# A change to a kernel

A Trainium2 kernel in Tile. Each change is traced through the code before it is run; then its result is given, and at the end why.

## The inputs

The reference program's inputs, by name, type and shape:

~~~text
x: float32 [8, 512, 256]
ctx_768: float32 [8, 512, 192]
g_xattn: float32 [1]
g_ffn: float32 [1]
L0_xattn_Wq: float32 [256, 256]
L0_xattn_bq: float32 [256]
L0_xattn_Wk: float32 [192, 256]
L0_xattn_bk: float32 [256]
L0_xattn_Wv: float32 [192, 256]
L0_xattn_bv: float32 [256]
L0_xattn_Wo: float32 [256, 256]
L0_xattn_bo: float32 [256]
L0_ffn_gate_weight: float32 [8, 256]
L0_ffn_w1: float32 [8, 1024, 256]
L0_ffn_b1: float32 [8, 1024]
L0_ffn_w2: float32 [8, 256, 1024]
L0_ffn_b2: float32 [8, 256]
~~~

## The kernel

This version passes the check below. Parts that the changes do not touch are left out, as marked.

~~~python
from contextlib import ExitStack
import numpy as np
import concourse.bass as bass
import concourse.tile as tile
from concourse import mybir
from concourse._compat import with_exitstack
from concourse.masks import make_identity
F32 = mybir.dt.float32
F32R = mybir.dt.float32r
I32 = mybir.dt.int32
AF = mybir.ActivationFunctionType
ALU = mybir.AluOpType
AX = mybir.AxisListType
PSUM = bass.MemoryType.PSUM
DRAM = bass.MemoryType.DRAM
B, S, D, CK = 8, 512, 256, 192
NH, DH = 16, 16
E, H = 8, 1024
P = 128
NT = B * S
NTT = NT // P
KTH = 4 * 256 * 6
SCALE = DH ** -0.5
CLAMP = 10000.0
NG = 2
CAP = 1792
def f32(ap):
    return ap.bitcast(F32)
@with_exitstack
def gated_block(ctx, tc, x, ctxT, gx, gf, Wq, bq, Wk, bk, Wv, bv, Wo, bo, gwT, w1T, b1T, w2T, b2, tri, before, total, inside, out):
    nc = tc.nc
    pe, act, dve, pool, sp = nc.tensor, nc.scalar, nc.vector, nc.gpsimd, nc.sync
    ar = ctx.enter_context(tc.tile_pool(name="ar", bufs=1))
    drp = ctx.enter_context(tc.tile_pool(name="drp", bufs=1, space=DRAM))
    dr2 = ctx.enter_context(tc.tile_pool(name="dr2", bufs=2, space=DRAM))
    ps_s = ctx.enter_context(tc.tile_pool(name="ps_s", bufs=3, space=PSUM))
    ps_x = ctx.enter_context(tc.tile_pool(name="ps_x", bufs=4, space=PSUM))
    ps_o = ctx.enter_context(tc.tile_pool(name="ps_o", bufs=1, space=PSUM))
    def ctile(shape, dt, name):
        return ar.tile(shape, dt, name=name, tag=name)
    NB = 3
    qs = [ctile([P, 8, S], F32R, f"qs{i}") for i in range(NB)]
    ks = [ctile([P, 4, S], F32R, f"ks{i}") for i in range(NB)]
    vs = [ctile([P, 4, NH, 32], F32, f"vs{i}") for i in range(2)]
    mxall = ctile([P, 2 * B, 32], F32, "mxall")
    ident = ctile([P, P], F32, "ident")
    make_identity(nc, ident)
    ones = ctile([P, P], F32, "ones")
    pool.memset(ones, 1.0)
    logits = ctile([P, NTT, E], F32, "logits")
# ... lines 51 to 56 stand in the diff
    xld = drp.tile([P, 2, NT], F32, name="xld")
    def split_w(raw, shape, name):
        hi, lo = ctile(shape, F32R, name + "h"), ctile(shape, F32R, name + "l")
        dve.tensor_copy(hi, raw)
        dve.tensor_tensor(lo, raw, f32(hi), ALU.subtract)
        return hi, lo
    def load_w(src, name):
        raw = ar.tile([P, 2, D], F32, name=name + "r", tag="wraw", bufs=2)
        act.dma_start(raw, src.rearrange("(c p) n -> p c n", p=P))
        return split_w(raw, [P, 2, D], name)
    def load_kv(src, name):
        raw = ar.tile([P, 2, D], F32, name=name + "r", tag="wraw", bufs=2)
        act.dma_start(raw[:, 0, :], src[0:P])
        act.dma_start(raw[0:64, 1, :], src[P:CK])
        act.dma_start(raw[64:P, 1, :], src[P:CK])
        hi, lo = split_w(raw, [P, 2, D], name)
        dve.memset(f32(lo)[64:P, 1, :], 0.0)
        return hi, lo
    def layernorm(src, name, eng=None):
        st = ar.tile([P, 4, 6], F32, name="st" + name, tag="st", bufs=2)
        mv = ar.tile([P, 4, 2], F32, name="mv" + name, tag="mv", bufs=2)
        for t in range(4):
            dve.bn_stats(st[:, t, :], src[:, t, :])
        for t in range(4):
            dve.bn_aggr(mv[:, t, :], st[:, t, :])
        v = ar.tile([P, 4], F32, name="v" + name, tag="v", bufs=2)
        r = ar.tile([P, 4], F32, name="r" + name, tag="r", bufs=2)
        u = ar.tile([P, 4], F32, name="u" + name, tag="u", bufs=2)
        nm = ar.tile([P, 4], F32, name="nm" + name, tag="nm", bufs=2)
        dve.tensor_scalar(v, mv[:, :, 1], 1e-5, None, ALU.add)
        sh = ar.tile([P, 4], I32, name="sh" + name, tag="sh", bufs=2)
        dve.tensor_scalar(sh, v.bitcast(I32), 1, None, ALU.logical_shift_right)
# ... lines 89 to 96 stand in the diff
        eng.tensor_scalar(nm, nm, -1.0, None, ALU.mult)
        xn = ar.tile([P, 4, D], F32, name="xn" + name, tag="xn")
        for t in range(4):
            act.activation(xn[:, t, :], src[:, t, :], AF.Identity, bias=nm[:, t : t + 1], scale=r[:, t : t + 1])
        return xn
    def transposed(xn, name, pst=ps_x, ptag="x"):
        hi = ar.tile([P, 2, S], F32R, name="h" + name, tag="xth")
        lo = ar.tile([P, 2, S], F32R, name="l" + name, tag="xtl")
        for c in range(2):
            pt = pst.tile([P, S], F32, name=f"pt{name}{c}", tag=ptag)
            for t in range(4):
                pe.transpose(pt[:, t * P : (t + 1) * P], xn[:, t, c * P : (c + 1) * P], ident)
            act.copy(hi[:, c, :], pt)
            dve.tensor_tensor(lo[:, c, :], pt, f32(hi[:, c, :]), ALU.subtract)
            yield
        return hi, lo
    FS, TS = 4, 1
    def iter_load(b):
        for _ in range(4):
            yield
        load(b)
    xbs, qds, kds, ods, raws, x2s = {}, {}, {}, {}, {}, {}
    def load(b):
        xb = xbs[b] = ar.tile([P, 4, D], F32, name=f"x{b}", tag="x", bufs=4)
        sp.dma_start(xb, x[b].rearrange("(t p) d -> p t d", p=P))
        c0 = ar.tile([P, S], F32, name=f"c0{b}", tag="c0")
        c1 = ar.tile([P, S], F32, name=f"c1{b}", tag="c1")
        sp.dma_start(c0, ctxT[b, 0:P])
        sp.dma_start(c1[0:64], ctxT[b, P:CK])
        sp.dma_start(c1[64:P], ctxT[b, P:CK])
        raws[b] = c0, c1
    def front(b):
        xb = xbs[b]
        c0, c1 = raws[b]
        c0h = ar.tile([P, S], F32R, name=f"c0h{b}", tag="c0h")
        c0l = ar.tile([P, S], F32R, name=f"c0l{b}", tag="c0l")
        c1x = ar.tile([P, S], F32R, name=f"c1x{b}", tag="c1x")
        xn = layernorm(xb, f"a{b}")
        pool.tensor_copy(c0h, c0)
        pool.tensor_tensor(c0l, c0, f32(c0h), ALU.subtract)
        pool.tensor_copy(c1x, c1)
        pool.tensor_tensor(c1x[64:P], c1[64:P], f32(c1x[64:P]), ALU.subtract)
        yield
        yield
        xth, xtl = yield from transposed(xn, f"xt{b}")
        qd = qds[b] = dr2.tile([2, 4, 2, 3, 16, S], F32, name=f"qd{b}", tag="qd")
        kd = kds[b] = dr2.tile([2, 4, 2, 3, 16, S], F32, name=f"kd{b}", tag="kd")
        for m in range(2):
# ... lines 145 to 147 left out
            for terms, bias, d, pieces, nm in ((kt, bks, kd, (0, 0, 1), "k"), (qt, bqs, qd, (0, 1, 0), "q")):
# ... lines 149 to 151 left out
                hl = ar.tile([P, 2, S], F32R, name=f"{nm}hl{b}{m}", tag=nm + "hl")
# ... lines 153 to 157 left out
        for _ in range(FS):
            yield
        vt = vs[b % 2]
        for t2 in range(2):
            pv = ps_x.tile([P, 2, D], F32, name=f"pv{b}{t2}", tag="x")
            for tt in range(2):
                ts_ = slice((2 * t2 + tt) * P, (2 * t2 + tt + 1) * P)
# ... lines 165 to 184 left out
    def maxima(g):
# ... lines 186 to 192 left out
        if hd == 7:
            pt = ps_x.tile([32, P], F32, name=f"pmt{h}", tag="x")
            pe.transpose(pt, mx, ident)
            mh = ar.tile([32, P], F32R, name=f"mh{h}", tag="mh")
            ml = ar.tile([32, P], F32R, name=f"ml{h}", tag="ml")
# ... lines 198 to 206 left out
    prs, pos, last = {}, {}, {}
    def scores(g):
        h, par, kt = g // 8, g // 4 % 2, g % 4
        q, k = qs[h % NB], ks[h % NB]
        pr = prs[g] = ar.tile([P, 4, S], F32, name=f"pr{g}", tag="pr", bufs=3)
        for i in range(4):
            pss = ps_s.tile([P, S], F32, name=f"pss{g}_{i}", tag="s")
# ... lines 214 to 234 left out
    def tail(b):
        pst, ptag = (ps_s, "s") if b == B - 1 else (ps_x, "x")
        xb, od = xbs[b], ods[b]
        eng = dve if b == B - 1 else pool
        sm = ar.tile([P, 64], F32, name=f"sm{b}", tag="sm", bufs=2)
# ... lines 240 to 243 left out
        oc = ar.tile([P, 2, S], F32, name=f"oc{b}", tag="oc")
        rc = ar.tile([P, 2, S], F32, name=f"rc{b}", tag="rc")
        for c in range(2):
            sp.dma_start(oc[:, c, :], od[c, :, :, 0:16, :].rearrange("i par d n -> (i par) d n"))
        for c in range(2):
            last["rc"] = sp.dma_start(rc[:, c, :], rd[c].rearrange("m (o n) -> m o n", o=1).broadcast_to([8, 16, S]))
# ... lines 250 to 252 left out
        for t in range(4):
            eng.tensor_tensor(xb[:, t, :], xb[:, t, :], tgbo, ALU.add)
        oh = ar.tile([P, 2, S], F32R, name=f"oh{b}", tag="oh")
        for c in range(2):
            eng.tensor_tensor(oc[:, c, :], oc[:, c, :], rc[:, c, :], ALU.mult)
            act.copy(oh[:, c, :], oc[:, c, :])
        ol = ar.tile([P, 2, S], F32R, name=f"ol{b}", tag="rc")
        for c in range(2):
            eng.tensor_tensor(ol[:, c, :], oc[:, c, :], f32(oh[:, c, :]), ALU.subtract)
        yield
        yield
        for t2 in range(2):
            pp = pst.tile([P, 2, D], F32, name=f"pp{b}{t2}", tag=ptag)
            for tt in range(2):
                ts_ = slice((2 * t2 + tt) * P, (2 * t2 + tt + 1) * P)
                terms = [(l[:, c, ts_], w[:, c, :]) for c in range(2) for l, w in ((oh, woh), (oh, wol), (ol, woh))]
                for i, (l, w) in enumerate(terms):
                    pe.matmul(pp[:, tt, :], l, w, start=i == 0, stop=i == len(terms) - 1)
            dve.scalar_tensor_tensor(
                xb[:, 2 * t2 : 2 * t2 + 2, :], pp, tg[:, 0:1], xb[:, 2 * t2 : 2 * t2 + 2, :], ALU.mult, ALU.add
            )
            yield
        if b < B // 2:
            sp.dma_start(x1d[b * S : (b + 1) * S].rearrange("(t p) d -> p t d", p=P), xb)
        xn2 = layernorm(xb, f"f{b}", eng)
        sp.dma_start(xn2d[b * S : (b + 1) * S].rearrange("(t p) d -> p t d", p=P), xn2)
        yield
        yield
        yield
        x2h, x2l = yield from transposed(xn2, f"x2{b}", pst, ptag)
        sp.dma_start(xhd[:, :, b * S : (b + 1) * S], f32(x2h))
        sp.dma_start(xld[:, :, b * S : (b + 1) * S], f32(x2l))
        x2s[b] = x2h, x2l
        yield
        pg = pst.tile([P, 4, E], F32, name=f"pg{b}", tag=ptag)
        for t in range(4):
            ts_ = slice(t * P, (t + 1) * P)
            terms = [(l[:, c, ts_], w[:, c, :]) for c in range(2) for l, w in ((x2h, gwh), (x2h, gwl), (x2l, gwh))]
            for i, (l, w) in enumerate(terms):
                pe.matmul(pg[:, t, :], l, w, start=i == 0, stop=i == len(terms) - 1)
        dve.tensor_copy(logits[:, 4 * b : 4 * b + 4, :], pg)
# ... lines 294 to 300 stand in the diff
        w2 = w2s[e] = ar.tile([P, 8, S], F32R, name=f"w2{e}", tag=f"qs{o}").rearrange("p (a b) (c d) -> p a (b c) d", a=2, d=D)
        b2s[e] = ar.tile([P, D], F32, name=f"b2{e}", tag="b2", bufs=2)
        sp.dma_start(b2s[e], b2[e : e + 1].broadcast_to([P, D]))
        for i in range(4):
            c, hs = i // 2, slice(i % 2 * 512, i % 2 * 512 + 512)
            raw = ar.tile([P, 2, D], F32, name=f"r1{e}{i}", tag="wraw", bufs=2).rearrange("p a d -> p (a d)")
# ... lines 307 to 312 stand in the diff
            raw = ar.tile([P, 2, D], F32, name=f"r2{e}{i}", tag="wraw", bufs=2)
# ... lines 314 to 319 stand in the diff
    def ffn(e, name, xh, xl, store, early=False):
        w1h, w1l, w2 = w1hs[e], w1ls[e], w2s[e]
        yps, ytag = (ps_x, "x") if e == 0 else (ps_s, "s")
        ys = [yps.tile([P, 2, D], F32, name=f"y{name}{i}", tag=ytag) for i in range(2)]
        for hc in range(8):
            hs = slice(hc * P, (hc + 1) * P)
            ph = ps_x.tile([P, S], F32, name=f"ph{name}{hc}", tag="x")
            terms = [(w[:, c, hs], xt[:, c, :]) for c in range(2) for w, xt in ((w1h, xh), (w1l, xh), (w1h, xl))]
            for i, (w, xt) in enumerate(terms):
                pe.matmul(ph, w, xt, start=i == 0, stop=i == len(terms) - 1)
            k = hcount[0] % 3
            hcount[0] += 1
            hf = ar.tile([P, S], F32, name=f"hf{name}{hc}", tag=HF[k])
            hh = ar.tile([P, S], F32R, name=f"hh{name}{hc}", tag=HH[k])
            hl = ar.tile([P, S], F32R, name=f"hl{name}{hc}", tag=HL[k])
# ... lines 335 to 341 stand in the diff
                for i, (h, a) in enumerate(((hh, 0), (hh, 1), (hl, 0))):
                    pe.matmul(y, h[:, tts], w2[:, a, hc, :], start=hc == 0 and i == 0 and tt % 2 == 0, stop=hc == 7 and i == 2 and tt % 2 == 1)
            yield
        ysb = ar.tile([P, 4, D], F32, name=f"ysb{name}", tag=("qhl", "khl")[ycount[0] % 2])
        ycount[0] += 1
        for i in range(2):
            part = ysb[:, 2 * i : 2 * i + 2, :]
            b2x = b2s[e].rearrange("p (o d) -> p o d", o=1).broadcast_to([P, 2, D])
            if early:
                act.copy(part, ys[i])
                pool.tensor_tensor(part, part, b2x, ALU.add)
            else:
                dve.tensor_tensor(part, ys[i], b2x, ALU.add)
        store(ysb)
    ycount = [0]
    dve.memset(f32(qs[0])[0:100], 0.0)
    dve.memset(f32(ks[0])[96:100], 1.0)
    load(0)
    sp.dma_start(b1s, b1T)
    sp.dma_start(graw[:, 0:1], gx.rearrange("(o e) -> o e", o=1).broadcast_to([P, 1]))
    sp.dma_start(graw[:, 1:2], gf.rearrange("(o e) -> o e", o=1).broadcast_to([P, 1]))
    act.activation(tg, graw, AF.Tanh)
    wkh, wkl = load_kv(Wk, "wk")
    wqh, wql = load_w(Wq, "wq")
    bqs, bks = ctile([P, 2], F32, "bqs"), ctile([P, 2], F32, "bks")
    act.dma_start(bqs, bq.rearrange("(c p) -> p c", p=P))
    act.dma_start(bks, bk.rearrange("(c p) -> p c", p=P))
    bvb, tgbo = ctile([P, D], F32, "bvb"), ctile([P, D], F32, "tgbo")
    wvh, wvl = load_kv(Wv, "wv")
    f0 = front(0)
    for _ in range(8):
        next(f0)
    pool.dma_start(bvb, bv.rearrange("(o d) -> o d", o=1).broadcast_to([P, D]))
    pool.dma_start(tgbo, bo.rearrange("(o d) -> o d", o=1).broadcast_to([P, D]))
# ... lines 376 to 381 left out
    for _ in f0:
        pass
    woh, wol = load_w(Wo, "wo")
    graw_w = ctile([P, 2, E], F32, "gwr")
    act.dma_start(graw_w, gwT.rearrange("(c p) e -> p c e", p=P))
    gwh, gwl = split_w(graw_w, [P, 2, E], "gw")
    pool.tensor_scalar(tgbo, tgbo, tg[:, 0:1], None, ALU.mult)
# ... lines 389 to 391 left out
    NR = 16 * B
    fronts = {16 * b - 24 - FS: b for b in range(1, B)}
    tails = {16 * b + 16 + TS: b for b in range(B)}
    running = []
    for g in range(-LEAD - FS, NR + 40):
        if g in fronts:
            b = fronts[g]
            running.append(front(b))
            if b + 1 < B:
                running.append(iter_load(b + 1))
        if g in tails:
            running.append(tail(tails[g]))
        if 0 <= g + LEAD < NR:
            maxima(g + LEAD)
        if 0 <= g < NR:
            scores(g)
        if 1 <= g < NR + 1:
            values(g - 1)
        if g >= 0 and g % 8 == 0 and g // 8 + 2 < 2 * B:
            stack(g // 8 + 2)
        if g == NR - 15:
            running.append(load_expert(0))
        for it in list(running):
            if next(it, 1) == 1:
                running.remove(it)
    assert not running
# ... lines 418 to 427 stand in the diff
    before_s = ar.tile([P, 2, D], F32, name="before", tag="wqh")
    for dst, src in ((tri_s, tri), (before_s, before), (total_s, total), (inside_s, inside)):
        sp.dma_start(dst, src)
    cmp_ = gates.rearrange("p t e -> p (t e)")
    def below(name, n):
        for j in range(n):
            dve.tensor_scalar(cmp_, lflat, f[:, j : j + 1].bitcast(F32), 0.0, ALU.is_lt, ALU.add, accum_out=cnt[:, j : j + 1])
# ... lines 435 to 458 stand in the diff
    tot = ctile([P, 2], F32, "tot")
    dve.tensor_copy(tot, pn)
    pr_ = ps_s.tile([P, NTT * E + NG * E], F32, name="prank", tag="s")
    rank, npg = pr_[:, 0 : NTT * E], pr_[:, NTT * E :]
    totb = [tot[:, i : i + 1].broadcast_to([P, P]) for i in range(2)]
    pe.matmul(rank, tri_s, kflat, start=True, stop=False)
    pe.matmul(rank, totb[0], before_s[:, 0, :], start=False, stop=False)
    pe.matmul(rank, totb[1], before_s[:, 1, :], start=False, stop=True)
    pe.matmul(npg, totb[0], total_s[:, 0, :], start=True, stop=False)
    pe.matmul(npg, totb[1], total_s[:, 1, :], start=False, stop=True)
    nk = ctile([P, NG * E], F32, "nk")
    dve.tensor_copy(nk, npg)
    place = ctile([P, NTT, E], I32, "place")
    fetch = ctile([P, NTT, E], I32, "fetch")
    v4 = "p (a g e) -> p a g e"
    dve.tensor_tensor(
        pa.rearrange(v4, g=NG, e=E),
        inside_s.rearrange("p (a g o) -> p a g o", g=NG, o=1).broadcast_to([P, NTT // NG, NG, E]),
        nk.rearrange("p (o g e) -> p o g e", o=1, g=NG).broadcast_to([P, NTT // NG, NG, E]),
        ALU.add,
    )
    dve.tensor_tensor(pa, pa, rank, ALU.subtract)
    dve.tensor_tensor(pb, rank, pa, ALU.subtract)
    dve.tensor_tensor(pb, pb, kflat, ALU.mult)
    dve.tensor_tensor(place.rearrange("p t e -> p (t e)"), pa, pb, ALU.add)
# ... lines 484 to 491 stand in the diff
        with tc.issue_after(last["rc"].ins):
            sp.dma_start(rows[i], xn2d[i * 2 * S : (i + 1) * 2 * S].rearrange("(u t p) d -> p u t d", p=P, u=2))
    accl = ar.tile([P, 8, S], F32, name="accl", tag="qs0").rearrange("p a (b d) -> p (a b) d", d=D)
    with tc.issue_after(last["rc"].ins):
        sp.dma_start(accl, x1d.rearrange("(t p) d -> p t d", p=P))
    def acc(t):
        return accl[:, t, :] if t < NTT // 2 else xbs[t // 4][:, t % 4, :]
    xcd = {(e, g): drp.tile([NT // NG, D], F32, name=f"xc{e}{g}") for e in range(1, E) for g in range(NG)}
    ycd = {(e, g): drp.tile([CAP, D], F32, name=f"yc{e}{g}") for e in range(1, E) for g in range(NG)}
# ... lines 501 to 514 stand in the diff
            sp.dma_start(yg, y0d[t2 * 2 * P : (t2 + 1) * 2 * P].rearrange("(t p) d -> p t d", p=P))
# ... lines 516 to 532 stand in the diff
        for g in range(NG):
            blocks += [(g, k + i) for i in range(min(4, NBK - k))]
    NTL = len(blocks) // 4
    def runs(j):
        r = []
        for i, (g, k) in enumerate(blocks[4 * j : 4 * j + 4]):
            if r and r[-1][0] == g:
                r[-1][2] += 1
            else:
                r.append([g, k, 1, i])
        return r
    def dview(t, k, n):
        return t[k * P : (k + n) * P].rearrange("(t p) d -> p t d", p=P)
    xcount = [0]
    def prepare(e, j):
        n = xcount[0] % 2
        xcount[0] += 1
        xc = ar.tile([P, 4, D], F32, name=f"xg{e}{j}", tag=("xn", "oc")[n])
        for g, k, m, i in runs(j):
            sp.dma_start(xc[:, i : i + m, :], dview(xcd[e, g], k, m))
        hi = ar.tile([P, 2, S], F32R, name=f"xgh{e}{j}", tag=("oh", "xth")[n])
        lo = ar.tile([P, 2, S], F32R, name=f"xgl{e}{j}", tag=("rc", "xtl")[n])
        for c in range(2):
            pt = ps_o.tile([P, S], F32, name=f"ptg{e}{j}{c}", tag="o")
            for t in range(4):
                pe.transpose(pt[:, t * P : (t + 1) * P], xc[:, t, c * P : (c + 1) * P], ident)
# ... lines 559 to 564 stand in the diff
    xq = ar.tile([P, 8, S], F32R, name="xq", tag="qs2").rearrange("p (i h c) n -> p i h c n", i=2, h=2)
    wload = None
    NE = 6
    for u in range(B):
        us = slice(u * S, (u + 1) * S)
        if u < 6:
            xh, xl = xq[:, u % 2, 0], xq[:, u % 2, 1]
        elif u == 6:
            xh = ar.tile([P, 2, S], F32R, name="x6h", tag="oh")
            xl = ar.tile([P, 2, S], F32R, name="x6l", tag="rc")
        else:
            xh, xl = x2s[u]
        if u < 7:
            sp.dma_start(f32(xh), xhd[:, :, us])
            sp.dma_start(f32(xl), xld[:, :, us])
        if u == 6:
            wload = load_expert(1)
        for hc, _ in enumerate(ffn(0, f"0_{u}_", xh, xl, lambda ysb: sp.dma_start(dview(y0d, 4 * u, 4), ysb), u < NE)):
            if wload and next(wload, 1) == 1:
                wload = None
            if u == B - 1 and hc == 3:
                nxt = prepare(1, 0)
    for e in range(1, E):
        todo = []
        if e == 1:
            todo += [(gather, 0, t2) for t2 in range(NTT // 2)]
        if e + 2 < E:
            todo += [(scatter, e + 2, t) for t in range(NTT)]
        wload = load_expert(e + 1) if e + 1 < E else None
        gdone = 0
        for j in range(NTL):
            xh, xl = nxt
            def store(ysb):
                for g, k, m, i in runs(j):
                    sp.dma_start(dview(ycd[e, g], k, m), ysb[:, i : i + m, :])
            for hc, _ in enumerate(ffn(e, f"{e}_{j}_", xh, xl, store)):
                if hc == 3 and (j + 1 < NTL or e + 1 < E):
# ... lines 602 to 618 stand in the diff
    a = {k: np.asarray(v) for k, v in inputs.items()}
    arrays = {
        "x": a["x"],
        "ctxT": a["ctx_768"].transpose(0, 2, 1),
        "gx": a["g_xattn"],
        "gf": a["g_ffn"],
        "Wq": a["L0_xattn_Wq"],
        "bq": a["L0_xattn_bq"],
        "Wk": a["L0_xattn_Wk"],
        "bk": a["L0_xattn_bk"],
        "Wv": a["L0_xattn_Wv"],
        "bv": a["L0_xattn_bv"],
        "Wo": a["L0_xattn_Wo"],
        "bo": a["L0_xattn_bo"],
        "gwT": a["L0_ffn_gate_weight"].T,
        "w1T": a["L0_ffn_w1"].transpose(0, 2, 1),
        "b1T": a["L0_ffn_b1"].reshape(E, H // P, P).transpose(2, 0, 1),
        "w2T": a["L0_ffn_w2"].transpose(0, 2, 1),
        "b2": a["L0_ffn_b2"],
    }
    t, n = np.arange(NTT * E) // E, np.arange(NTT * E) % E
    same = (n[:, None] == n[None, :]) & (t[:, None] % NG == t[None, :] % NG)
# ... lines 641 to 643 left out
    arrays["total"] = same[:, : NG * E].astype(np.float32).reshape(2, P, -1).transpose(1, 0, 2)
    arrays["inside"] = (np.arange(NTT)[None, :] // NG * P + p[:, None]).astype(np.float32)
    arrays = {k: np.ascontiguousarray(v) for k, v in arrays.items()}
    nc = bacc.Bacc("TRN2", target_bir_lowering=False, num_devices=1)
    args = [nc.dram_tensor(n, v.shape, mybir.dt.from_np(v.dtype), kind="ExternalInput").ap() for n, v in arrays.items()]
    args.append(nc.dram_tensor("out", (B, S, D), F32, kind="ExternalOutput").ap())
    with tile.TileContext(nc, schedule_with_timeline_sim=True) as tc:
        gated_block(tc, *args)
    r = run_bass_kernel_spmd(nc, [arrays], core_ids=[0])
    return r.results[0]["out"]
~~~

## The check

Each version is built for the chip and then run in the instruction-level simulator with its race detector on. The run must end, and the outputs must be finite and agree with the reference within bounds. A version can fail by a data race, a semaphore race, a deadlock, NaN or inf, wrong values, a read of memory that it has not written, or a refusal by the build. The simulator fills memory that was never written with NaN and refuses most reads of bytes that still belong to an earlier tile. Tile gives a tile its slot at its first write; tiles of one tag take their slots in the order in which the code first writes them, while other ready work may be reordered; a deadlock over slots is found when the kernel is built.

## Change 1, to the kernel above

~~~diff
--- before.py
+++ after.py
@@ -51,6 +51,7 @@
     b1s = ctile([P, E, H // P], F32, "b1s")
     tg = ctile([P, 2], F32, "tg")
     graw = ctile([P, 2], F32, "graw")
+    sq = ctile([P, E, 8], F32, "sq")
     x1d = drp.tile([NT // 2, D], F32, name="x1d")
     xn2d = drp.tile([NT, D], F32, name="xn2d")
     xhd = drp.tile([P, 2, NT], F32, name="xhd")
@@ -89,8 +90,8 @@
         dve.tensor_scalar(r.bitcast(I32), sh, -1.0, 1597463007.0, ALU.mult, ALU.add)
         eng = eng or pool
         for _ in range(3):
-            eng.tensor_tensor(u, r, r, ALU.mult)
-            eng.tensor_tensor(u, u, v, ALU.mult)
+            eng.tensor_tensor(u, r, v, ALU.mult)
+            eng.tensor_tensor(u, u, r, ALU.mult)
             eng.tensor_scalar(u, u, -0.5, 1.5, ALU.mult, ALU.add)
             eng.tensor_tensor(r, r, u, ALU.mult)
         eng.tensor_tensor(nm, mv[:, :, 0], r, ALU.mult)
@@ -294,7 +295,7 @@
         yield
     w1hs, w1ls, w2s, b2s = {}, {}, {}, {}
     def load_expert(e):
-        eng = dve if e == 1 else pool
+        eng = pool if e == 0 else dve
         o = 1 + e % 2
         w1h = w1hs[e] = ar.tile([P, 4, S], F32R, name=f"w1h{e}", tag=f"ks{o}").rearrange("p (c h) n -> p c (h n)", c=2)
         w1l = w1ls[e] = ar.tile([P, 4, S], F32R, name=f"w1l{e}", tag=f"vs{o - 1}").rearrange("p (c h) n -> p c (h n)", c=2)
@@ -307,6 +308,7 @@
             sp.dma_start(raw, w1T[e, c * P : (c + 1) * P, hs])
             eng.tensor_copy(w1h[:, c, hs], raw)
             eng.tensor_tensor(w1l[:, c, hs], raw, f32(w1h[:, c, hs]), ALU.subtract)
+            act.activation(raw, raw, AF.Square, accum_out=sq[:, e, i : i + 1])
             yield
         for i in range(4):
             cs = slice(2 * i, 2 * i + 2)
@@ -314,6 +316,7 @@
             sp.dma_start(raw, w2T[e].rearrange("(c p) d -> p c d", p=P)[:, cs])
             eng.tensor_copy(w2[:, 0, cs], raw)
             eng.tensor_tensor(w2[:, 1, cs], raw, f32(w2[:, 0, cs]), ALU.subtract)
+            act.activation(raw, raw, AF.Square, accum_out=sq[:, e, 4 + i : 5 + i])
             yield
     HF, HH, HL = ("c0", "c1", "wkh"), ("c0h", "c0l", "wkl"), ("c1x", "wvh", "wvl")
     hcount = [0]
@@ -335,7 +338,7 @@
             with tc.issue_after(last["exp"].ins):
                 act.activation(hf, ph, AF.Gelu_apprx_tanh, bias=b1s[:, e, hc : hc + 1])
             act.copy(hh, hf)
-            (pool if early else dve).tensor_tensor(hl, hf, f32(hh), ALU.subtract)
+            last["hl"] = (pool if early else dve).tensor_tensor(hl, hf, f32(hh), ALU.subtract)
             for tt in range(4):
                 tts = slice(tt * P, (tt + 1) * P)
                 y = ys[tt // 2][:, tt % 2, :]
@@ -418,10 +421,15 @@
     lflat = logits.rearrange("p t e -> p (t e)")
     gates = ar.tile([P, D], F32, name="gates", tag="tgbo").rearrange("p (t e) -> p t e", e=E)
     kp = ar.tile([P, 2, D], F32, name="kp", tag="wql")
-    keep, pa = kp[:, 0, :].rearrange("p (t e) -> p t e", e=E), kp[:, 1, :]
+    pa = kp[:, 1, :]
     pb = ar.tile([P, D], F32, name="pb", tag="bvb")
     cnt, one = ctile([P, 4], F32, "cnt"), ctile([P, 4], F32, "one")
-    T, xm, inc, f = (ctile([P, n], I32, nm) for nm, n in (("T", 1), ("xm", 1), ("inc", 1), ("f", 3)))
+    txif = ctile([P, 6], I32, "txif")
+    T, xm, inc, f = (txif[:, i : i + n] for i, n in ((0, 1), (1, 1), (2, 1), (3, 3)))
+    good = ar.tile([P, 16], F32, name="good", tag="mh")
+    bad = ar.tile([P, 1], I32, name="bad", tag="ml")
+    b2m = ar.tile([P, E * D // P], F32, name="b2m", tag="sm", bufs=2)
+    sp.dma_start(b2m, b2.rearrange("e (a n) -> (e a) n", n=E * D // P))
     tri_s, total_s, inside_s = (
         ctile(sh, F32, n) for sh, n in (([P, P], "tri"), ([P, 2, NG * E], "total"), ([P, NTT], "inside"))
     )
@@ -435,24 +443,26 @@
         pc = ps_s.tile([P, 3], F32, name=name, tag="s")
         pe.matmul(pc[:, 0:n], ones, cnt[:, 0:n], start=True, stop=True)
         return pc[:, 0:n]
-    dve.memset(f, 0)
-    pc = below("pcs", 1)
-    dve.tensor_scalar(one[:, 0:1], pc, KTH - 0.5, None, ALU.is_lt)
-    dve.tensor_scalar(inc, one[:, 0:1], 1.0, -1.0, ALU.mult, ALU.add)
-    dve.tensor_scalar(xm, inc, -2147483648, None, ALU.bitwise_or)
-    dve.tensor_scalar(T, inc, -1, -2147483648, ALU.bitwise_xor, ALU.bitwise_and)
-    bits = [(b, 2) for b in range(29, 0, -2)] + [(0, 1)]
-    for bit, n in bits:
-        m = 2**n - 1
-        for j in range(m):
-            dve.scalar_tensor_tensor(f[:, j : j + 1], T, (j + 1) << bit, xm, ALU.bitwise_or, ALU.bitwise_xor)
-        pc = below(f"pc{bit}", m)
-        dve.tensor_scalar(one[:, 0:m], pc, KTH - 0.5, 0.0, ALU.is_lt, ALU.add, accum_out=cnt[:, 3:4])
-        dve.tensor_scalar(inc, cnt[:, 3:4], float(1 << bit), None, ALU.mult)
-        dve.tensor_tensor(T, T, inc, ALU.bitwise_or)
-    dve.tensor_tensor(f[:, 0:1], T, xm, ALU.bitwise_xor)
-    kflat = keep.rearrange("p t e -> p (t e)")
-    dve.tensor_scalar(kflat, lflat, f[:, 0:1].bitcast(F32), None, ALU.is_ge)
+    def threshold(tag, kflat):
+        dve.memset(f, 0)
+        pc = below(f"pcs{tag}", 1)
+        dve.tensor_scalar(one[:, 0:1], pc, KTH - 0.5, None, ALU.is_lt)
+        dve.tensor_scalar(inc, one[:, 0:1], 1.0, -1.0, ALU.mult, ALU.add)
+        dve.tensor_scalar(xm, inc, -2147483648, None, ALU.bitwise_or)
+        dve.tensor_scalar(T, inc, -1, -2147483648, ALU.bitwise_xor, ALU.bitwise_and)
+        bits = [(b, 2) for b in range(29, 0, -2)] + [(0, 1)]
+        for bit, n in bits:
+            m = 2**n - 1
+            for j in range(m):
+                dve.scalar_tensor_tensor(f[:, j : j + 1], T, (j + 1) << bit, xm, ALU.bitwise_or, ALU.bitwise_xor)
+            pc = below(f"pc{tag}{bit}", m)
+            dve.tensor_scalar(one[:, 0:m], pc, KTH - 0.5, 0.0, ALU.is_lt, ALU.add, accum_out=cnt[:, 3:4])
+            dve.tensor_scalar(inc, cnt[:, 3:4], float(1 << bit), None, ALU.mult)
+            dve.tensor_tensor(T, T, inc, ALU.bitwise_or)
+        dve.tensor_tensor(f[:, 0:1], T, xm, ALU.bitwise_xor)
+        dve.tensor_scalar(kflat, lflat, f[:, 0:1].bitcast(F32), None, ALU.is_ge)
+    kflat = kp[:, 0, :]
+    threshold("", kflat)
     pn = ps_s.tile([P, 2], F32, name="pn", tag="s")
     for i in range(2):
         pe.matmul(pn[:, i : i + 1], kflat[:, i * P : (i + 1) * P], ones[:, 0:1], start=True, stop=True)
@@ -484,8 +494,10 @@
     dve.tensor_tensor(pa, rank, kflat, ALU.mult)
     dve.tensor_scalar(fetch.rearrange("p t e -> p (t e)"), pa, CAP - 1.0, None, ALU.min)
     gflat = gates.rearrange("p t e -> p (t e)")
-    dve.tensor_tensor(gflat, lflat, kflat, ALU.mult)
-    dve.tensor_scalar(gflat, gflat, tg[:, 1:2], None, ALU.mult)
+    def gate(kflat):
+        dve.tensor_tensor(gflat, lflat, kflat, ALU.mult)
+        dve.tensor_scalar(gflat, gflat, tg[:, 1:2], None, ALU.mult)
+    gate(kflat)
     rows = [ar.tile([P, 4, S], F32, name=f"rows{i}", tag=t, bufs=n) for i, (t, n) in enumerate((("pr", 3),) * 3 + (("ks0", 1),))]
     rows = [r.rearrange("p (u a) (b d) -> p u (a b) d", u=2, d=D) for r in rows]
     for i in range(4):
@@ -501,14 +513,15 @@
     y0d = drp.tile([NT, D], F32, name="y0d")
     def scatter(e, t):
         with ExitStack() as order:
-            if e > 1:
-                order.enter_context(tc.issue_after(last["scatter", e - 1].ins))
-            last["scatter", e] = pool.indirect_dma_start(
+            if "pool" in last:
+                order.enter_context(tc.issue_after(last["pool"].ins))
+            last["pool"] = pool.indirect_dma_start(
                 out=xcd[e, t % NG][:, :],
                 out_offset=bass.IndirectOffsetOnAxis(ap=place[:, t, e : e + 1], axis=0),
                 in_=rows[t // 8][:, t // 4 % 2, t % 4, :],
                 in_offset=None,
             )
+    pending = []
     def gather(e, t2):
         yg = ar.tile([P, 2, D], F32, name=f"yg{e}{t2}", tag=("wqh", "wql", "woh", "wol")[t2 % 4])
         if e == 0:
@@ -516,17 +529,26 @@
         for i in range(2):
             t = 2 * t2 + i
             if e:
-                pool.indirect_dma_start(
-                    out=yg[:, i, :],
-                    out_offset=None,
-                    in_=ycd[e, t % NG][0 : min(CAP, P * (t // NG + 1)), :],
-                    in_offset=bass.IndirectOffsetOnAxis(ap=fetch[:, t, e : e + 1], axis=0),
-                )
-            dve.scalar_tensor_tensor(acc(t), yg[:, i, :], gates[:, t, e : e + 1], acc(t), ALU.mult, ALU.add)
-        if e == E - 1 and t2 % 2:
-            u = t2 // 2
-            src = accl[:, 4 * u : 4 * u + 4, :] if u < B // 2 else xbs[u]
-            sp.dma_start(out[u].rearrange("(t p) d -> p t d", p=P), src)
+                with tc.issue_after(last["pool"].ins):
+                    last["pool"] = pool.indirect_dma_start(
+                        out=yg[:, i, :],
+                        out_offset=None,
+                        in_=ycd[e, t % NG][0 : min(CAP, P * (t // NG + 1)), :],
+                        in_offset=bass.IndirectOffsetOnAxis(ap=fetch[:, t, e : e + 1], axis=0),
+                    )
+        pending.append((e, t2, yg, hcount[0]))
+    def accumulate(wait):
+        while pending and hcount[0] - pending[0][3] >= wait:
+            e, t2, yg, _ = pending.pop(0)
+            with tc.issue_after(last["hl"].ins):
+                for i in range(2):
+                    t = 2 * t2 + i
+                    dve.scalar_tensor_tensor(acc(t), yg[:, i, :], gates[:, t, e : e + 1], acc(t), ALU.mult, ALU.add)
+            if e == E - 1 and t2 % 2:
+                u = t2 // 2
+                src = accl[:, 4 * u : 4 * u + 4, :] if u < B // 2 else xbs[u]
+                sp.dma_start(out[u].rearrange("(t p) d -> p t d", p=P), src)
+    AW = 4
     NBK = CAP // P
     blocks = []
     for k in range(0, NBK, 4):
@@ -559,6 +581,209 @@
             act.copy(hi[:, c, :], pt)
             dve.tensor_tensor(lo[:, c, :], pt, f32(hi[:, c, :]), ALU.subtract)
         return hi, lo
+    def verdict():
+        tests = (
+            (mxall.rearrange("p h n -> p (h n)"), ALU.is_le, CLAMP / SCALE),
+            (mxall.rearrange("p h n -> p (h n)"), ALU.is_ge, -(CLAMP - 125.0) / SCALE),
+            (lflat, ALU.is_le, 3e38),
+            (lflat, ALU.is_ge, -3e38),
+            (nk[:, 1:E], ALU.is_le, float(CAP)),
+            (nk[:, E + 1 : 2 * E], ALU.is_le, float(CAP)),
+            (sq.rearrange("p e i -> p (e i)"), ALU.is_le, 1e18),
+            (b1s.rearrange("p e c -> p (e c)"), ALU.is_le, 1e9),
+            (b1s.rearrange("p e c -> p (e c)"), ALU.is_ge, -1e9),
+            (b2m, ALU.is_le, 1e9),
+            (b2m, ALU.is_ge, -1e9),
+        )
+        trash = ar.tile([P, S], F32, name="trash", tag="c1")
+        every = 0
+        for i, (src, op, lim) in enumerate(tests):
+            n = src.shape[1]
+            every += n * P
+            dve.tensor_scalar(trash[:, 0:n], src, lim, 0.0, op, ALU.add, accum_out=good[:, i : i + 1])
+        n = len(tests)
+        dve.tensor_reduce(good[:, n : n + 1], good[:, 0:n], AX.X, ALU.add)
+        pv = ps_o.tile([P, 1], F32, name="verdict", tag="o")
+        pe.matmul(pv, ones, good[:, n : n + 1], start=True, stop=True)
+        dve.tensor_scalar(bad, pv, every - 0.5, None, ALU.is_lt)
+    def anything():
+        g2 = ar.tile([P, 8, S], F32, name="wsl", tag="qs0").rearrange("p a n -> p (a n)")
+        wos = g2[:, 0:512].rearrange("p (c n) -> p c n", c=2)
+        gws = g2[:, 512 : 512 + 16].rearrange("p (c n) -> p c n", c=2)
+        bos = g2[:, 528 : 528 + D]
+        sp.dma_start(wos, Wo.rearrange("(c p) n -> p c n", p=P))
+        sp.dma_start(gws, gwT.rearrange("(c p) e -> p c e", p=P))
+        sp.dma_start(bos, bo.rearrange("(o d) -> o d", o=1).broadcast_to([P, D]))
+        nans = g2[:, 1024 : 1024 + 64].rearrange("p (h t) -> p h t", t=4)
+        od_ = drp.tile([NT, D], F32, name="od_")
+        nd = drp.tile([B * NH, P, 4], F32, name="nd")
+        xtd = drp.tile([P, 2, NT], F32, name="xtd")
+        x1e = drp.tile([NT, D], F32, name="x1e")
+        ld = drp.tile([NT, E], F32, name="ld")
+        gd = drp.tile([E, NT], F32, name="gd")
+        rowv = "(t p) d -> p t d"
+        def turned(src, name):
+            t = ar.tile([P, 2, S], F32, name=name, tag="xth")
+            for c in range(2):
+                pt = ps_x.tile([P, S], F32, name=f"{name}p{c}", tag="x")
+                for i in range(4):
+                    pe.transpose(pt[:, i * P : (i + 1) * P], src[:, i, c * P : (c + 1) * P], ident)
+                act.copy(t[:, c, :], pt)
+            return t
+        with tc.For_i(0, B, 1) as b:
+            xb = ar.tile([P, 4, D], F32, name="xa", tag="x", bufs=4)
+            sp.dma_start(xb, x[bass.ds(b, 1)].rearrange("o (t p) d -> p (o t) d", p=P))
+            cx = ar.tile([P, 2, S], F32, name="cxa", tag="oc")
+            sp.dma_start(cx[:, 0, :], ctxT[bass.ds(b, 1), 0:P].rearrange("o p n -> p (o n)"))
+            sp.dma_start(cx[0:64, 1, :], ctxT[bass.ds(b, 1), P:CK].rearrange("o p n -> p (o n)"))
+            xt = turned(layernorm(xb, "xa"), "xta")
+            with tc.For_i(0, NH, 1) as h:
+                hs = bass.ds(h * DH, DH)
+                w = ar.tile([P, 3, 2, DH], F32, name="wa", tag="c0")
+                bb = ar.tile([P, 2], F32, name="ba", tag="c0h")
+                bvh = ar.tile([P, DH], F32, name="bva", tag="c0l")
+                sp.dma_start(w[:, 0], Wq[:, hs].rearrange("(c p) n -> p c n", p=P))
+                for i, wd in ((1, Wk), (2, Wv)):
+                    sp.dma_start(w[:, i, 0], wd[0:P, hs])
+                    sp.dma_start(w[0:64, i, 1], wd[P:CK, hs])
+                sp.dma_start(bb[0:DH, 0:1], bq[hs].rearrange("(d o) -> d o", o=1))
+                sp.dma_start(bb[0:DH, 1:2], bk[hs].rearrange("(d o) -> d o", o=1))
+                sp.dma_start(bvh, bv[hs].rearrange("(o d) -> o d", o=1).broadcast_to([P, DH]))
+                qk = ar.tile([P, 2, S], F32, name="qka", tag="xtl")
+                for i, (src, rows1) in enumerate(((xt, P), (cx, 64))):
+                    pq = ps_x.tile([P, S], F32, name=f"pqa{i}", tag="x")
+                    pe.matmul(pq[0:DH], w[:, i, 0], src[:, 0], start=True, stop=False)
+                    pe.matmul(pq[0:DH], w[0:rows1, i, 1], src[0:rows1, 1], start=False, stop=True)
+                    act.activation(qk[0:DH, i], pq[0:DH], AF.Identity, bias=bb[0:DH, i : i + 1])
+                va = ar.tile([P, 4, DH], F32, name="va", tag="c1")
+                for t in range(4):
+                    ts_ = slice(t * P, (t + 1) * P)
+                    pv = ps_x.tile([P, DH], F32, name=f"pva{t}", tag="x")
+                    pe.matmul(pv, cx[:, 0, ts_], w[:, 2, 0], start=True, stop=False)
+                    pe.matmul(pv, cx[0:64, 1, ts_], w[0:64, 2, 1], start=False, stop=True)
+                    dve.tensor_tensor(va[:, t], pv, bvh, ALU.add)
+                oa = ar.tile([P, 4, DH], F32, name="oa", tag="c1x")
+                na = ar.tile([P, 4], F32, name="na", tag="wkh")
+                st = ar.tile([P, 8], F32, name="sta", tag="wkl")
+                for t in range(4):
+                    pss = ps_s.tile([P, S], F32, name=f"psa{t}", tag="s")
+                    pe.matmul(pss, qk[0:DH, 0, t * P : (t + 1) * P], qk[0:DH, 1], start=True, stop=True)
+                    sc = ar.tile([P, 2, S], F32, name=f"sca{t}", tag="oh")
+                    pr = ar.tile([P, 2, S], F32, name=f"pra{t}", tag="rc")
+                    act.copy(sc[:, 0], pss)
+                    dve.tensor_tensor(sc[:, 1], sc[:, 0], sc[:, 0], ALU.is_equal)
+                    dve.tensor_reduce(na[:, t : t + 1], sc[:, 1], AX.X, ALU.add)
+                    dve.tensor_scalar(sc[:, 0], sc[:, 0], SCALE, CLAMP, ALU.mult, ALU.min)
+                    dve.tensor_scalar(sc[:, 0], sc[:, 0], -CLAMP, None, ALU.max)
+                    dve.tensor_reduce(st[:, 0:1], sc[:, 0], AX.X, ALU.max)
+                    dve.tensor_scalar(st[:, 1:2], st[:, 0:1], -1.0, None, ALU.mult)
+                    act.activation(pr[:, 0], sc[:, 0], AF.Exp, bias=st[:, 1:2])
+                    dve.tensor_reduce(st[:, 2:3], pr[:, 0], AX.X, ALU.add)
+                    dve.reciprocal(st[:, 3:4], st[:, 2:3])
+                    dve.tensor_scalar(pr[:, 0], pr[:, 0], st[:, 3:4], None, ALU.mult)
+                    pt = ps_x.tile([P, S], F32, name=f"pta{t}", tag="x")
+                    for i in range(4):
+                        pe.transpose(pt[:, i * P : (i + 1) * P], pr[:, 0, i * P : (i + 1) * P], ident)
+                    act.copy(pr[:, 1], pt)
+                    po = ps_o.tile([P, DH], F32, name=f"poa{t}", tag="o")
+                    for i in range(4):
+                        pe.matmul(po, pr[:, 1, i * P : (i + 1) * P], va[:, i], start=i == 0, stop=i == 3)
+                    dve.tensor_copy(oa[:, t], po)
+                sp.dma_start(od_[bass.ds(b * S, S), hs].rearrange(rowv, p=P), oa)
+                sp.dma_start(nd[bass.ds(b * NH + h, 1)].rearrange("o p t -> p (o t)"), na)
+        nall = ar.tile([P, B * NH, 4], F32, name="nall", tag="x", bufs=4)
+        sp.dma_start(nall, nd.rearrange("h p t -> p h t"))
+        dve.tensor_reduce(good[:, 0:1], nall.rearrange("p h t -> p (h t)"), AX.X, ALU.add)
+        pn_ = ps_o.tile([P, 1], F32, name="pnan", tag="o")
+        pe.matmul(pn_, ones, good[:, 0:1], start=True, stop=True)
+        dve.tensor_scalar(bad, pn_, float(B * NH * S) * S - S / 2, None, ALU.is_lt)
+        with tc.If(nc.values_load(bad[0:1, 0:1], min_val=0, max_val=1) > 0):
+            wv_ = ar.tile([P, 2, D], F32, name="wva", tag="oh")
+            bv_ = ar.tile([P, D], F32, name="bvu", tag="c0")
+            sp.dma_start(wv_[:, 0], Wv[0:P])
+            sp.dma_start(wv_[0:64, 1], Wv[P:CK])
+            sp.dma_start(bv_, bv.rearrange("(o d) -> o d", o=1).broadcast_to([P, D]))
+            with tc.For_i(0, B, 1) as b:
+                cx = ar.tile([P, 2, S], F32, name="cxu", tag="oc")
+                sp.dma_start(cx[:, 0, :], ctxT[bass.ds(b, 1), 0:P].rearrange("o p n -> p (o n)"))
+                sp.dma_start(cx[0:64, 1, :], ctxT[bass.ds(b, 1), P:CK].rearrange("o p n -> p (o n)"))
+                vu = ar.tile([P, 4, D], F32, name="vu", tag="x", bufs=4)
+                for t in range(4):
+                    ts_ = slice(t * P, (t + 1) * P)
+                    pv = ps_x.tile([P, D], F32, name=f"pvu{t}", tag="x")
+                    pe.matmul(pv, cx[:, 0, ts_], wv_[:, 0], start=True, stop=False)
+                    pe.matmul(pv, cx[0:64, 1, ts_], wv_[0:64, 1], start=False, stop=True)
+                    dve.tensor_tensor(vu[:, t], pv, bv_, ALU.add)
+                    dve.tensor_scalar(vu[:, t], vu[:, t], 1.0 / S, None, ALU.mult)
+                pu = ps_o.tile([P, D], F32, name="pu", tag="o")
+                for t in range(4):
+                    pe.matmul(pu, ones, vu[:, t], start=t == 0, stop=t == 3)
+                ou = ar.tile([P, 4, D], F32, name="ou", tag="xn")
+                for t in range(4):
+                    dve.tensor_copy(ou[:, t], pu)
+                sp.dma_start(od_[bass.ds(b * S, S)].rearrange(rowv, p=P), ou)
+        with tc.For_i(0, B, 1) as b:
+            bs = bass.ds(b * S, S)
+            xb = ar.tile([P, 4, D], F32, name="xe", tag="x", bufs=4)
+            sp.dma_start(xb, x[bass.ds(b, 1)].rearrange("o (t p) d -> p (o t) d", p=P))
+            ob = ar.tile([P, 4, D], F32, name="obe", tag="oc")
+            sp.dma_start(ob, od_[bs].rearrange(rowv, p=P))
+            ot = turned(ob, "ote")
+            for t in range(4):
+                pp = ps_x.tile([P, D], F32, name=f"ppe{t}", tag="x")
+                for c in range(2):
+                    pe.matmul(pp, ot[:, c, t * P : (t + 1) * P], wos[:, c], start=c == 0, stop=c == 1)
+                dve.tensor_tensor(ob[:, t], pp, bos, ALU.add)
+                dve.scalar_tensor_tensor(xb[:, t], ob[:, t], tg[:, 0:1], xb[:, t], ALU.mult, ALU.add)
+            sp.dma_start(x1e[bs].rearrange(rowv, p=P), xb)
+            xt = turned(layernorm(xb, "xe"), "xte")
+            sp.dma_start(xtd[:, :, bs], xt)
+            le = ar.tile([P, 4, E], F32, name="le", tag="c0")
+            for t in range(4):
+                pg = ps_x.tile([P, E], F32, name=f"pge{t}", tag="x")
+                for c in range(2):
+                    pe.matmul(pg, xt[:, c, t * P : (t + 1) * P], gws[:, c], start=c == 0, stop=c == 1)
+                dve.tensor_copy(le[:, t], pg)
+            sp.dma_start(ld[bs].rearrange(rowv, p=P), le)
+        sp.dma_start(logits, ld.rearrange(rowv, p=P))
+        kept = ar.tile([P, D], F32, name="kept", tag="wql")
+        threshold("e", kept)
+        gate(kept)
+        for e in range(E):
+            sp.dma_start(gd[e : e + 1].rearrange("o (t p) -> p (o t)", p=P), gates[:, :, e])
+        with tc.For_i(0, B, 1) as u:
+            us = bass.ds(u * S, S)
+            ac = ar.tile([P, 4, D], F32, name="ace", tag="oh")
+            xt = ar.tile([P, 2, S], F32, name="xtf", tag="xth")
+            sp.dma_start(ac, x1e[us].rearrange(rowv, p=P))
+            sp.dma_start(xt, xtd[:, :, us])
+            with tc.For_i(0, E, 1) as e:
+                es = bass.ds(e, 1)
+                w1 = ar.tile([P, 4, S], F32, name="w1e", tag="ks0").rearrange("p (c h) n -> p c (h n)", c=2)
+                w2 = ar.tile([P, 4, S], F32, name="w2e", tag="vs0").rearrange("p c (h d) -> p (c h) d", d=D)
+                b1e = ar.tile([P, H // P], F32, name="b1e", tag="c0l")
+                b2e = ar.tile([P, D], F32, name="b2e", tag="c0h")
+                ge = ar.tile([P, 4], F32, name="ge", tag="c1x")
+                sp.dma_start(w1, w1T[es].rearrange("o (c p) h -> p (o c) h", p=P))
+                sp.dma_start(w2, w2T[es].rearrange("o (c p) d -> p (o c) d", p=P))
+                sp.dma_start(b1e, b1T[:, es].rearrange("p o c -> p (o c)"))
+                sp.dma_start(b2e, b2[es].broadcast_to([P, D]))
+                sp.dma_start(ge, gd[es, us].rearrange("o (t p) -> p (o t)", p=P))
+                ys = [ps_s.tile([P, 2, D], F32, name=f"ye{i}", tag="s") for i in range(2)]
+                for hc in range(8):
+                    ph = ps_x.tile([P, S], F32, name=f"phe{hc}", tag="x")
+                    for c in range(2):
+                        pe.matmul(ph, w1[:, c, hc * P : (hc + 1) * P], xt[:, c], start=c == 0, stop=c == 1)
+                    hf = ar.tile([P, S], F32, name=f"hfe{hc}", tag=HF[hc % 2])
+                    act.activation(hf, ph, AF.Gelu_apprx_tanh, bias=b1e[:, hc : hc + 1])
+                    for t in range(4):
+                        y = ys[t // 2][:, t % 2, :]
+                        pe.matmul(y, hf[:, t * P : (t + 1) * P], w2[:, hc], start=hc == 0 and t % 2 == 0, stop=hc == 7 and t % 2 == 1)
+                for t in range(4):
+                    y = ar.tile([P, D], F32, name=f"yb{t}", tag="b2", bufs=2)
+                    dve.tensor_tensor(y, ys[t // 2][:, t % 2, :], b2e, ALU.add)
+                    dve.scalar_tensor_tensor(ac[:, t], y, ge[:, t : t + 1], ac[:, t], ALU.mult, ALU.add)
+            sp.dma_start(out[bass.ds(u, 1)].rearrange("o (t p) d -> p (o t) d", p=P), ac)
     for e in (1, 2):
         for t in range(NTT):
             scatter(e, t)
@@ -602,17 +827,23 @@
                     nxt = prepare(e, j + 1) if j + 1 < NTL else prepare(e + 1, 0)
                 if j and wload and next(wload, 1) == 1:
                     wload = None
-                for _ in range(1):
-                    if todo:
-                        fn, *args = todo.pop(0)
-                        fn(*args)
+                accumulate(AW)
+                if todo:
+                    fn, *args = todo.pop(0)
+                    fn(*args)
             ready = min(min(k for g2, k in [b for b in blocks[4 * j + 4 :] if b[0] == g] + [(g, NTT)]) for g in range(NG)) * NG
             if e > 0:
                 while gdone * 2 + 2 <= min(ready, NTT):
                     todo.append((gather, e, gdone))
                     gdone += 1
+        if e == E - 1:
+            verdict()
         for fn, *args in todo:
             fn(*args)
+            if e == E - 1:
+                accumulate(0)
+    with tc.If(nc.values_load(bad[0:1, 0:1], min_val=0, max_val=1) > 0):
+        anything()
 def kernel(**inputs):
     import concourse.bacc as bacc
     from concourse.bass_utils import run_bass_kernel_spmd
~~~

### Trace

**Step 1, inventory in diff order.**
- `sq` [P, 8, 8] F32 is added, 256 bytes per partition.
- `layernorm`: the product order becomes r·v, then ·r, on `u`.
- `load_expert`: the engine is Pool for e = 0 and Vector otherwise. An in-place `Square` on `raw` (tag `wraw`, 2 slots) writes columns of `sq`.
- `ffn`: the `hl` subtract is kept in `last["hl"]`.
- Threshold setup: `keep` becomes `kflat`. `T, xm, inc, f` become slices of `txif`. `good` (tag `mh`), `bad` (`ml`) and `b2m` (`sm`) are added.
- `threshold` and `gate` become functions.
- `scatter` and `gather` are chained by `last["pool"]`. The multiply-adds move to `accumulate`, fed by `pending`.
- `verdict` and `anything` are added, plus a closing `If`.

**Step 2, layernorm.** `u = r*v`, then `u = u*r`, is the same product up to rounding. `u` is written before it is read. The next two operations are unchanged, so the result holds.

**Step 3, `sq`.** Is each of the 64 columns written before `verdict`? The first loop writes `sq[:, e, i : i + 1]` for i = 0..3 and the second writes `4 + i : 5 + i`. The eight experts are loaded by `load_expert(0)`, `load_expert(1)` and `load_expert(e + 1)` for e = 1..6. Each generator needs 8 yields. With `if j and wload`, 6 × 8 = 48 steps are available per expert. All are written.

Does `Square` destroy `raw` too early? Both `eng` reads of `raw` are traced before it, so the overwrite waits for them. The slot's next DMA waits for all accessors. The Trainium skill's ScalarE page lists Square and an accumulator output, so the operand form is legal.

**Step 4, threshold.** `txif` has 6 columns: T 0, xm 1, inc 2, f 3..5. None overlap. `memset(f, 0)` touches 3..5, and the `accum_out` goes to `cnt`, with 4 columns. `kflat = kp[:, 0, :]` names the bytes that `keep` had, [P, 256]. `kp[:, 1, :]` is `pa`, disjoint. Values are unchanged. The final `f[:, 0:1]` is written on Vector from `T` and `xm`, both tracked within the tile.

**Step 5, borrowed tags.** `good` takes 64 bytes in a tag whose tile is [32, P] F32R, 512 bytes. `bad` takes 4 bytes. `b2m` is [P, 16] in a 64-column tag; `b2` gives 8 × 16 = 128 rows. The attention users of `mh`, `ml` and `sm` are traced earlier and not after. Each tile is first written after its predecessor's last access.

**Step 6, the ring of four `yg` tiles.** NBK = 14, so there are 28 blocks and NTL = 7, giving 56 pops per expert. In the loop, `accumulate(AW)` runs before the pop. A gather queued at hcount h is consumed at h + 4, just before gather t2 + 4 takes the same tag. In steady state the new write follows the old read.

Expert 1 queues 16 (e = 0) + 32 scatters + 16 gathers = 64, leaving 8 for `for fn, *args in todo`. That loop does not call `accumulate` for e < 7. Gathers t2 = 8..15 are therefore traced with 4..7 still pending. Gather 8 writes a tile of the tag that t2 = 4 holds, before the read of t2 = 4 is traced. Deadlock or overwrite?

**Step 7, that suspicion followed.** These are distinct tiles, so t2 = 4's read still names its own tile. The release of a tile depends on all accessors, including reads traced later. So gather 8 waits for the multiply-add of t2 = 4, and data is not lost.

For a cycle, that multiply-add would have to need something behind gather 8. Its inputs are gather 4, `gates` and `acc`. Its added edge is `issue_after(last["hl"].ins)`, the first `hl` of expert 2, hcount H + 1. That `hl` needs `prepare(2, 0)`, traced at hc == 3 of j = 6, and expert 2's weights, loaded by Vector and SP. Expert 2's rows were scattered in `for e in (1, 2)`, ahead of the chain. No Pool instruction behind gather 8 is needed.

Gather 12 waits for the multiply-add of t2 = 8, traced at H + 4 after that point's `hl`. The same reasoning applies. Scatters of expert 4 queue behind gather 15 on Pool, but they are first needed by `prepare(4, 0)` in expert 3. No cycle.

**Step 8, does Vector order add one?** At H + 4 the pops are t2 = 7..15 in order. Multiply-add 8 precedes multiply-add 12, and gather 12 needs only 8. Moving `load_expert` to Vector puts weight splits for e + 1 beside these. Those wait on DMAs and on expert e − 1's matmuls, not on later Pool work. The order is satisfiable.

**Step 9, last expert.** There are 16 gathers and no scatters, with leftovers after j = 6. `accumulate(0)` after each `fn` drains everything. The first leftover gather may precede up to four pending reads in the trace, and step 7 covers it. At t2 odd, the output DMA follows the two multiply-adds of t2 and all earlier ones, because `pending.pop(0)` keeps order. `last["hl"]` is from Vector by then, since `early` is false from u = 6.

**Step 10, `last["pool"]`.** The first scatter meets no key and adds no edge. `scatter` of e = 1 runs before any gather with e > 0; gathers with e = 0 do not touch the key. No KeyError.

**Step 11, verdict.** Widths: 512 + 512 + 256 + 256 + 7 + 7 + 64 + 64 + 64 + 16 + 16 = 1774; × 128 = 227072, exact in FP32. `trash` holds 512. There are 11 tests, and the sum goes in column 11 of 16. `nk[:, 1:E]` and `nk[:, E + 1 : 2 * E]` lie in 16. `pv` is one `ps_o` bank, and the matmul of `ones` spreads the total to all partitions. `bad` = total < 227071.5, so 0 for ordinary data.

Is `mxall` fully written? The writer is in left-out lines, but [P, 16, 32] matches 16 groups of 8 heads by 4 tiles.

**Step 12, `anything`, which must build.** Its `wsl` is [P, 8, S] in `qs0`, and slices reach 784 of 4096. `cx` rows 64.. of half 1 are unwritten, but the reads use `cx[0:64, 1]` and `src[0:rows1, 1]` with rows1 = 64. `w` for Q is loaded in full; K and V are read to 64. Each matmul output is at most 512 FP32, one bank. PSUM demand is at most 3 `s`, 4 `x`, 1 `o`, with each ring's tiles released in order; `ys` holds two `s` slots and nothing else there asks for a third. GpSimd work stays in `layernorm`, in SBUF. Single-slot `oh`, `rc`, `xth`, `xtl` are each rewritten only after their last read. The DMAs have no casts and are issued on SP. The nested `If` reloads `bad` after it is rewritten. With `bad` = 0 the simulator skips the body, so its writes to `out` do not meet the earlier ones.

**Step 13, weighing.** No certain fault was found. The riskiest access is the leftover gather into a `yg` tag whose earlier read is traced later. It is closed by the pending tile's own name in `pending.append((e, t2, yg, hcount[0]))` together with release on all accessors. What remains is mainly a refusal by the build inside the large dynamic branch, or a slot cycle there. The forecast is a pass.

Verdict before the run: it passes the check (chance of passing: 75 in 100).

### Result

The version passed the check.

## Why change 1 passed

A near version deadlocked:

~~~text
DeadlockException: Deadlock detected!
Tile yg01_8731 (needed by I-8732, InstDMACopy from kernel.py::528) is waiting for a slot of tag 'wql' of pool 'ar' (bufs=1); all of that tag's slots are held by kp_6483.
Tile b26_16439 (needed by I-16440, InstDMACopy from kernel.py::304) is waiting for a slot of tag 'b2' of pool 'ar' (bufs=2); all of that tag's slots are held by b24_12729, b25_14584.
Tile r162_16507 (needed by I-16508, InstDMACopy from kernel.py::308) is waiting for a slot of tag 'wraw' of pool 'ar' (bufs=2); all of that tag's slots are held by r160_16441, r161_16474.
[cut]
~~~

From that version to this one:

~~~diff
--- before.py
+++ after.py
@@ -422,5 +422,5 @@
     gates = ar.tile([P, D], F32, name="gates", tag="tgbo").rearrange("p (t e) -> p t e", e=E)
     kp = ar.tile([P, 2, D], F32, name="kp", tag="wql")
-    keep, pa = kp[:, 0, :].rearrange("p (t e) -> p t e", e=E), kp[:, 1, :]
+    pa = kp[:, 1, :]
     pb = ar.tile([P, D], F32, name="pb", tag="bvb")
     cnt, one = ctile([P, 4], F32, "cnt"), ctile([P, 4], F32, "one")
@@ -444,5 +444,5 @@
         pe.matmul(pc[:, 0:n], ones, cnt[:, 0:n], start=True, stop=True)
         return pc[:, 0:n]
-    def threshold(tag):
+    def threshold(tag, kflat):
         dve.memset(f, 0)
         pc = below(f"pcs{tag}", 1)
@@ -462,6 +462,6 @@
         dve.tensor_tensor(f[:, 0:1], T, xm, ALU.bitwise_xor)
         dve.tensor_scalar(kflat, lflat, f[:, 0:1].bitcast(F32), None, ALU.is_ge)
-    kflat = keep.rearrange("p t e -> p (t e)")
-    threshold("")
+    kflat = kp[:, 0, :]
+    threshold("", kflat)
     pn = ps_s.tile([P, 2], F32, name="pn", tag="s")
     for i in range(2):
@@ -495,8 +495,8 @@
     dve.tensor_scalar(fetch.rearrange("p t e -> p (t e)"), pa, CAP - 1.0, None, ALU.min)
     gflat = gates.rearrange("p t e -> p (t e)")
-    def gate():
+    def gate(kflat):
         dve.tensor_tensor(gflat, lflat, kflat, ALU.mult)
         dve.tensor_scalar(gflat, gflat, tg[:, 1:2], None, ALU.mult)
-    gate()
+    gate(kflat)
     rows = [ar.tile([P, 4, S], F32, name=f"rows{i}", tag=t, bufs=n) for i, (t, n) in enumerate((("pr", 3),) * 3 + (("ks0", 1),))]
     rows = [r.rearrange("p (u a) (b d) -> p u (a b) d", u=2, d=D) for r in rows]
@@ -747,6 +747,7 @@
             sp.dma_start(ld[bs].rearrange(rowv, p=P), le)
         sp.dma_start(logits, ld.rearrange(rowv, p=P))
-        threshold("e")
-        gate()
+        kept = ar.tile([P, D], F32, name="kept", tag="wql")
+        threshold("e", kept)
+        gate(kept)
         for e in range(E):
             sp.dma_start(gd[e : e + 1].rearrange("o (t p) -> p (o t)", p=P), gates[:, :, e])
~~~

The easiest place to break is tag `wql`, which has one slot. `kp` takes it for the keep mask, and later every `yg` with `t2 % 4 == 1` needs it. In the passing version the last accesses to `kp` are the rank arithmetic and `gate(kflat)`, all traced before the first gather, so its slot comes free. The rarely taken branch opens its own tile, `kept = ar.tile([P, D], F32, name="kept", tag="wql")`, and passes it to `threshold("e", kept)` and `gate(kept)`. That tile is first written after the last `yg` of the tag.

The near version called `threshold("e")` and `gate()`, which used the outer `kflat`, a view of `kp`. Those accesses sit inside the final `If`. A tile is released only after all its accessors, a rule of Tile that the trace also used, so `kp` had to live until the end of the kernel. The message names exactly this pair: `yg01_8731` waits for tag `wql`, "held by kp_6483". The gathers come before the branch, which rewrites `gates` that their multiply-adds read, so neither can go first. The waits for `b26_16439` and `r162_16507` are likely consequences. A branch with `bad` equal to 0 still counts when slots are assigned.

On a chip. No chip run of this version is shown, and a pass in the simulator leaves that open.

The trace in hindsight. The forecast was right, but the deciding point was missed. Step 4 noted that `kflat` names `kp` bytes and stopped there. Step 5 examined only `mh`, `ml` and `sm`. Step 12 checked reuse of `oh`, `rc`, `xth` and `xtl`, never `wql`.

Step 9 is false in "may precede up to four pending reads": for the last expert gathers 8 to 11 pop on the first four trips of j = 6 and are consumed on the last four, so none is pending before leftover gathers 12 to 15.

Step 12 is false in "slices reach 784 of 4096": `nans` reaches 1088, though it is unused.

Steps 6 to 8 recount correctly, and the clean build settles their cycle doubt. Step 11's `mxall` coverage rested on left-out lines. The run does not show whether the branch's values are right.

To carry over. When a helper is called again from a late or conditional block in Tile, list the outer tiles it captures and check that no tile of the same tag must be written between the first use and that late call, unless another slot of the tag can come free for it.
